# A change to a kernel

A Trainium2 kernel in raw Bass. Each change is traced through the code before it is run; then its result is given, and at the end why.

## The inputs

From the reference program:

~~~python
kernel_name = 'mk_decoder_preln_d1_seqx_r4_af5c03'
~~~

The reference program's inputs, by name, type and shape:

~~~text
x: float32 [8, 256, 512]
ctx_2048: float32 [8, 256, 512]
L0_attn_Wq: float32 [512, 512]
L0_attn_Wkv: float32 [512, 512]
L0_attn_Wo: float32 [512, 512]
L0_attn_bo: float32 [512]
L0_xattn_ssm_kernel: float32 [32, 512]
L0_xattn_D: float32 [32]
L0_ffn_gate_w: float32 [64, 512]
L0_ffn_e_bias: float32 [64]
L0_ffn_w1: float32 [64, 256, 512]
L0_ffn_w2: float32 [64, 512, 256]
L0_ffn_shared_up_w: float32 [1024, 512]
L0_ffn_shared_down_w: float32 [512, 1024]
~~~

## The kernel

This version passes the check below. Parts that the changes do not touch are left out, as marked.

~~~python
import numpy as np
from contextlib import ExitStack
import concourse.bass as bass
from concourse import mybir
P = 128
B, S, D = 8, 256, 512
T = B * S
NT = T // P
DC = D // P
H, KVH, HD = 16, 8, 32
NEG = -1e9
WIN, GLOB = 128, 64
QB = 3
SH, SD = 32, 8
NPAIR = 36
E, K, NG, TKG, CAP, I = 64, 6, 8, 4, 128, 256
SHD = 1024
ROWS = T + P
XW = D + E
EPS = 1e-5
NBANK = 8
class Fills:
    def __init__(self, before, names, times=1):
        self.before, self.at, per = list(before), {}, [0] * NBANK
        for name, bank in names:
            assert name not in self.at, name
            self.at[name] = (bank, per[bank])
            per[bank] += 1
        self.per = per
        self.after = [a + times * b for a, b in zip(before, per)]
    def bank(self, name):
        return self.at[name][0]
    def free(self, name, i=0):
        bank, n = self.at[name]
        return (self.before[bank] + n + 1) + i * self.per[bank]
    def drained(self, name, i=0):
        return self.free(name, i) + 1
    def all_drained(self, bank):
        return self.after[bank] + 1
    def filled(self, name, i=0):
        bank, n = self.at[name]
        return (self.before[bank] + n + 1) + i * self.per[bank]
def program(nc, a, out):
    f32, u32 = mybir.dt.float32, mybir.dt.uint32
    ALU, ACT, AX = mybir.AluOpType, mybir.ActivationFunctionType, mybir.AxisListType
    V, G, A, TE = nc.vector, nc.gpsimd, nc.scalar, nc.tensor
    ds = bass.ds
    toep = nc.dram_tensor("toeplitz_rows", (SH, P + D), f32, kind="Internal").ap()
    xrows = nc.dram_tensor("token_rows", (ROWS, XW), f32, kind="Internal").ap()
    acc = [nc.dram_tensor(f"routed_sum{k}", (ROWS, D), f32, kind="Internal").ap() for k in range(2)]
    ctx = ExitStack()
    with ctx:
        def sb(name, shape, dt=f32):
            return ctx.enter_context(nc.sbuf_tensor(name, shape, dt))
        def sem(name):
            return ctx.enter_context(nc.semaphore(name))
        X = sb("residual", [P, NT, D])
        QT2 = sb("features_T", [P, DC, T])
        x3T = QT2
        ident = sb("ident", [P, P])
        stats1 = sb("stats1", [P, 4, 6])
# ... lines 62 to 68 left out
        zeros = sb("zeros", [P, D])
        kpad = sb("padded_kernels", [SH, P + D])
        dcol = sb("skip_gain", [SH, 1])
        idxU = sb("slot_rows_u32", [P, E + 8], u32)
        idxg = sb("gather_rows", [P, 8], u32)
        idxs = sb("scatter_rows", [P, 2], u32)
        AREA = 34400
        arena = sb("arena", [P, AREA])
        place = [0]
        def carve(shape, at=None, rows=P):
            n = int(np.prod(shape))
            if at is not None:
                place[0] = at
            v = arena[0:rows, place[0]:place[0] + n]
            place[0] += n
            assert place[0] <= AREA, place[0]
            if len(shape) > 1:
                names = "abcde"[:len(shape)]
                v = v.rearrange(f"p ({' '.join(names)}) -> p {' '.join(names)}",
                                **{c: s for c, s in zip(names, shape)})
            return v
# ... lines 90 to 106 left out
        prob = carve([2, KVH, QB, P])
        pT_at = place[0]
        pT = carve([KVH, QB, P])
        negmax = carve([2, KVH, QB])
        rowsum = carve([2, KVH, QB])
        rinv = carve([2, KVH, QB])
        osb = carve([QB, D // 2])
        oT = carve([4, S])
        inv_s = carve([64])
        asum = carve([4])
        edec = carve([4])
        cgate = carve([3])
        tq = carve([3, D], at=pT_at)
        tk = carve([3, D // 2])
        NTR = 4
        O2 = carve([DC, B, S], at=0)
        tring = carve([NTR, D])
        cring = carve([NTR, DC * B, 12])
        kvb = carve([2, DC * B, NPAIR])
        qx = carve([2, DC * B, 12])
        prodb = carve([DC * B, 8, 8])
        assert place[0] <= 18944
        NW = 4
        wring = carve([NW, 2048], at=16896)
        suT = carve([DC, SHD])
        sdT = carve([SHD // P, D])
        gwT = carve([DC, E])
        ebias = carve([E])
        tri = carve([64])
        x3 = carve([2, D], at=8192)
        W = carve([NT, E])
        t1 = carve([NT, E])
        t2 = carve([NT, E])
        t3 = carve([NT, E])
        t4 = carve([NT, E])
        t5 = carve([NT, E])
        g1 = carve([NT, 8])
        g2 = carve([NT, 8])
        m8 = carve([NT, 8])
        cnt = carve([NT])
        assert place[0] <= 16896, place[0]
        rev = carve([T], at=12288, rows=E)
        key = carve([T], rows=E)
# ... lines 150 to 154 left out
        UE = 8
# ... lines 156 to 160 left out
        FG = 2
        fin = carve([2, 2, FG, D], at=0)
        ps = ctx.enter_context(nc.psum_tensor("ps", [P, NBANK, 512], f32))
        full = [sem(f"bank{k}_filled") for k in range(NBANK)]
        empt = [sem(f"bank{k}_drained") for k in range(NBANK)]
# ... lines 166 to 174 left out
        xln_ready = sem("xln_ready")
        bo_added = sem("bo_added")
        asum_ready = sem("asum_ready")
        edec_ready = sem("edec_ready")
        cgate_ready = sem("cgate_ready")
        tq_ready = sem("rope_cos_part_ready")
        rope_ready = sem("rope_ready")
        max_ready = sem("row_max_ready")
        prob_ready = sem("prob_ready")
        stats2_ready = sem("ln2_stats_ready")
        rstd2_ready = sem("ln2_rstd_ready")
        xl2_ready = sem("xl2_ready")
        head_loaded = [sem(f"head_slot{k}_loaded") for k in range(NTR)]
        kv_ready = sem("kv_products_ready")
        qx_ready = sem("q_cyclic_ready")
        ffnw_loaded = sem("ffn_weights_loaded")
        conv_filled = [sem(f"head_slot{k}_multiplied") for k in range(NTR)]
        conv_used = [sem(f"head_slot{k}_products_taken") for k in range(NTR)]
        conv_done = sem("heads_convolved")
        stats3_ready = sem("ln3_stats_ready")
        rstd3_ready = sem("ln3_rstd_ready")
        x3_ready = [sem(f"x3_slot{k}_ready") for k in range(2)]
        x3_written = [sem(f"x3_slot{k}_written") for k in range(2)]
        score_ready = sem("exp_logits_ready")
        sel_ready = sem("selection_ready")
        rev_ready = sem("token_keys_ready")
        gates_ready = sem("gates_ready")
        gates_written = sem("gates_written")
        idxf_ready = sem("slot_tokens_ready")
        idx_ready = sem("slot_rows_ready")
        hid_ready = sem("shared_hidden_ready")
        wexp_loaded = [sem(f"expert_weights_slot{k}_loaded") for k in range(NW)]
        xg_loaded = [sem(f"gathered_slot{k}_loaded") for k in range(UE)]
        hsq_ready = sem("expert_hidden_ready")
        y_filled = [sem(f"expert_out_slot{k}_filled") for k in range(UE)]
        y_ready = [sem(f"expert_rows{k}_ready") for k in range(2)]
        y_added = [sem(f"expert_rows{k}_added") for k in range(2)]
# ... lines 212 to 218 left out
        def rot(*fills):
            for f in fills:
                names.append((f, 4 + turn[0] % 4))
                turn[0] += 1
        def scores(b, c):
            names.extend(((("s", b, c, g), g) for g in range(4)))
# ... lines 225 to 232 left out
        scores(1, 1)
        rot(*[("pv", 0, q) for q in range(QB)])
        rot(*[("pT", 1, 0, q) for q in range(QB)])
        rot(("mean", 0), *[("oT", 0, c) for c in range(2)])
        rot(*[("pT", 1, 1, q) for q in range(QB)])
        rot(*[("wo", 0, h) for h in range(2)])
        rot(*[("pv", 1, q) for q in range(QB)])
        rot(("mean", 1), *[("oT", 1, c) for c in range(2)])
        rot(*[("wo", 1, h) for h in range(2)])
        ORDER_A = [x for x, _ in names]
        FA = Fills([0] * NBANK, names, 4)
        FQ = Fills(FA.after, [(("x2T", t), 4 + t % 4) for t in range(NT)])
        names = [(("o", t), t % 4) for t in range(NT)] + [(("x3T", t), t % 2) for t in range(NT)]
        names += [(("logit", 0), 2), (("logit", 1), 3)]
        names += [(("selT", q), 4 + q) for q in range(4)] + [(("idxT",), 7)]
        FC = Fills(FQ.after, names)
        names = []
        for c in range(4):
            names += [(("up", c, j), j % 4) for j in range(SHD // P)]
            names += [(("dn", c, j), 4 + j % 2) for j in range(4)]
        FS = Fills(FC.after, names)
        FE = Fills(FS.after, [(("xgT", s), s % 2) for s in range(UE)] + [(("h", s), 2 + s % 2) for s in range(UE)],
                   E // UE)
        block = ctx.enter_context(nc.Block())
        @block.sync
        def _(sp):
            for s in (*empt, *conv_used, *conv_filled, *y_filled, *y_ready, hsq_ready):
                sp.sem_inc(s, 1)
            sp.sem_inc(scatter_landed, 2)
            sp.sem_inc(x_loaded, 16)
            with sp.Fori(0, 4) as i:
                sp.wait_ge(x_loaded, i * 16 + 16)
                sp.dma_start(X[:, ds(i * 4, 4), :],
                             a["x"][ds(i * (4 * P), 4 * P), :].rearrange("(t p) d -> p t d", p=P)).then_inc(x_loaded, 16)
            sp.wait_ge(w_loaded, 16 * 6)
            sp.wait_ge(consts_ready, 1)
            for t in range(ROWS // P):
                for k in range(2):
                    sp.dma_start(acc[k][t * P:(t + 1) * P, :], zeros[:]).then_inc(zero_written, 16)
            sp.dma_start(xrows[T:ROWS, 0:D], zeros[:]).then_inc(zero_written, 16)
            sp.dma_start(xrows[T:ROWS, D:XW], zeros[:, 0:E]).then_inc(zero_written, 16)
            sp.wait_ge(xl2_ready, NT)
            for k in range(4, 8):
                sp.wait_ge(empt[k], FQ.all_drained(k))
            sp.wait_ge(toep_written, 16)
            toep_v = bass.AP(toep.tensor, 1, [[P + D, SH], [1, P], [1, D]])
            with sp.Fori(0, SH // NTR) as i:
                for s in range(NTR):
                    sp.wait_ge(conv_filled[s], i + 1)
                    sp.wait_ge(toep_written, 16)
                    sp.dma_start(tring[:, s:s + 1, :], toep_v[ds(i * NTR + s, 1), :, :].rearrange("h p d -> p h d"))\
                      .then_inc(head_loaded[s], 16)
                    sp.dma_start(cring[:, s, :, :].rearrange("p m i -> p (m i)"),
                                 a["ctxE"][ds((i * NTR + s) * P, P), :]).then_inc(head_loaded[s], 16)
            for t in range(NT):
                sp.wait_ge(x3_ready[t % 2], t // 2 + 1)
                sp.dma_start(xrows[t * P:(t + 1) * P, 0:D], x3[:, t % 2, :]).then_inc(x3_written[t % 2], 16)
            sp.wait_ge(gates_ready, 1)
            sp.dma_start(xrows[0:T, D:XW].rearrange("(t p) c -> p t c", p=P), W).then_inc(gates_written, 16)
            with sp.Fori(0, E // UE) as i:
                for s in range(UE):
                    sp.wait_ge(y_filled[(s - NW) % UE], i + (s // NW + 1))
                    sp.wait_ge(gates_ready, 1)
                    sp.dma_start(wring[:, s % NW, :], a["wexp"][ds((i * UE + s) * P, P), :])\
                      .then_inc(wexp_loaded[s % NW], 16)
            for k in range(2):
# ... lines 299 to 315 left out
        def _(pool):
# ... lines 317 to 323 left out
            G.affine_select(out=ident[:], in_=ident[:], compare_op=ALU.not_equal, fill=1.0, base=0,
                            pattern=[[-1, P]], channel_multiplier=1).then_inc(consts_ready, 1)
            pool.wait_ge(small_loaded, 32)
            G.tensor_tensor(kpad[:, P:P + 1], kpad[:, P:P + 1], dcol[:], ALU.add).then_inc(pad_ready, 1)
            pool.wait_ge(w_loaded, 16 * 6)
            with pool.Fori(0, 4) as i:
                pool.wait_ge(stats_ready, i + 1)
                G.tensor_tensor(rstd1[:], meanvar1[:, :, 1], eps[:, 0:4], ALU.add)
                G.drain()
                G.tensor_tensor(rstd1[:], rstd1[:], minus_half[:, 0:4], ALU.pow).then_inc(rstd_ready, 1)
                pool.wait_ge(xln_ready, i * 4 + 4)
                G.tensor_tensor(X[:, ds(i * 4, 4), :], X[:, ds(i * 4, 4), :],
                                bo.unsqueeze(1).broadcast_to((P, 4, D)), ALU.add).then_inc(bo_added, 1)
                for m in range(3):
                    cos = rope[:, min(m, 1), 0, :]
                    kfill = ("kmix",) if m == 0 else ("kv", m - 1)
                    pool.wait_ge(empt[FA.bank(kfill)], FA.drained(kfill, i))
                    pool.wait_ge(empt[FA.bank(("q", m))], FA.drained(("q", m), i))
                    G.tensor_tensor(tk[:, m, :].rearrange("p (h d) -> p h d", d=HD),
                                    ks[:, m, :].rearrange("p (h d) -> p h d", d=HD),
                                    cos.unsqueeze(1).broadcast_to((P, KVH, HD)), ALU.mult)
                    G.tensor_tensor(tq[:, m, :].rearrange("p (h d) -> p h d", d=HD),
                                    qs[:, m, :].rearrange("p (h d) -> p h d", d=HD),
                                    cos.unsqueeze(1).broadcast_to((P, H, HD)), ALU.mult).then_inc(tq_ready, 1)
            pool.wait_ge(stats2_ready, 1)
            G.tensor_tensor(rstd[:], meanvar[:, :, 1], eps[:], ALU.add)
            G.drain()
            G.tensor_tensor(rstd[:], rstd[:], minus_half[:], ALU.pow).then_inc(rstd2_ready, 1)
            qv = QT2[:].rearrange("p l (b s) -> p (l b) s", b=B)
            for k in range(4, 8):
                pool.wait_ge(empt[k], FQ.all_drained(k))
            with pool.Fori(0, SH // NTR) as i:
                for s in range(NTR):
                    h = i * NTR + s
                    pool.wait_ge(conv_used[(s + 2) % NTR], i + (s // 2 + 1))
                    G.tensor_copy(qx[:, s % 2, :, 0:SD], qv[:, :, ds(h * SD, SD)])
                    G.tensor_copy(qx[:, s % 2, :, SD:12], qv[:, :, ds(h * SD, 4)]).then_inc(qx_ready, 1)
                    pool.wait_ge(head_loaded[s], i * 32 + 32)
                    c = cring[:, s, :, :]
                    G.tensor_tensor(kvb[:, s % 2, :, 0:32].rearrange("p m (d i) -> p m d i", d=4),
                                    c[:, :, 0:SD].unsqueeze(2).broadcast_to((P, DC * B, 4, SD)),
                                    bass.AP(c.tensor, c.offset, [list(c.ap[0]), [12, DC * B], [1, 4], [1, SD]]),
                                    ALU.mult)
                    G.tensor_tensor(kvb[:, s % 2, :, 32:36], c[:, :, 0:4], c[:, :, 4:8], ALU.mult)\
                     .then_inc(kv_ready, 1)
            pool.wait_ge(stats3_ready, 1)
            G.tensor_tensor(rstd[:], meanvar[:, :, 1], eps[:], ALU.add)
            G.drain()
            G.tensor_tensor(rstd[:], rstd[:], minus_half[:], ALU.pow).then_inc(rstd3_ready, 1)
            pool.wait_ge(sel_ready, 1)
            G.iota(rev, [[-1, T]], base=T, channel_multiplier=0, allow_small_or_imprecise_dtypes=True)
            G.iota(slotno, [[1, P]], base=0, channel_multiplier=0, allow_small_or_imprecise_dtypes=True)\
             .then_inc(rev_ready, 1)
            for c in range(4):
                for j in range(SHD // P):
                    pool.wait_ge(empt[FS.bank(("up", c, j))], FS.drained(("up", c, j)))
                    G.tensor_tensor(hid[:, c % 2, j, :], hid[:, c % 2, j, :], hid[:, c % 2, j, :], ALU.mult)\
                     .then_inc(hid_ready, 1)
            for k in range(2):
                pool.wait_ge(x3_written[k], 16 * (NT // 2))
            pool.wait_ge(gates_written, 16)
            pool.wait_ge(zero_written, 16 * (2 * (ROWS // P) + 2))
            pool.wait_ge(idx_ready, 1)
            def gather(s):
                pool.indirect_dma_start(xg[:, s, :], None, xrows, bass.IndirectOffsetOnAxis(ap=idxg[:, s:s + 1], axis=0))\
                    .then_inc(xg_loaded[s], 16)
            def scatter(s, i):
                pool.wait_ge(y_ready[s % 2], i * (UE // 2) + (s // 2 + 2))
                pool.sem_inc(scatters_begun, 1)
                pool.indirect_dma_start(acc[s % 2], bass.IndirectOffsetOnAxis(ap=idxs[:, s % 2:s % 2 + 1], axis=0),
                                        ysb[:, s % 2, :], None, compute_op=ALU.add).then_inc(y_added[s % 2], 16)
            def landed(s, i):
                pool.wait_ge(y_added[s % 2], i * (8 * UE) + (16 * (s // 2) + 16))
                pool.sem_inc(scatter_landed, 1)
            last = E // UE - 1
            for s in range(UE):
                gather(s)
            scatter(0, 0)
            with pool.Fori(0, last) as i:
                for s in range(UE):
                    scatter((s + 1) % UE, i + (s + 1) // UE)
# ... lines 405 to 411 left out
        def _(act):
            def load(dst, name, s):
                act.dma_start(dst, a[name]).then_inc(s, 16)
            load(wq, "wq", w_loaded)
            load(kpad[:, P:], "kern", small_loaded)
# ... lines 417 to 421 left out
            load(wo, "wo", w_loaded)
            act.wait_ge(pad_ready, 1)
            act.dma_start(toep[:], kpad[:]).then_inc(toep_written, 16)
            def evacuate(fills, name, i, dst, src, scale=None):
                bank = fills.bank(name)
                act.wait_ge(full[bank], fills.filled(name, i))
                kw = {} if scale is None else {"scale": scale}
                A.activation(dst, src, ACT.Copy, **kw).then_inc(empt[bank], 1)
            def quad(bank, rows=P):
                return ps[0:rows, bank, :].rearrange("p (c t) -> p c t", c=4)
            def exps(b, c, i):
                act.wait_ge(max_ready, i * 4 + 2 * b + c + 1)
                for g in range(4):
                    for q in range(QB):
                        k = 4 * c + g
                        ins = A.activation(prob[:, b, k, q, :], prob[:, b, k, q, :], ACT.Exp,
                                           bias=negmax[:, b, k, q:q + 1], scale=1.0,
                                           accum_out=rowsum[:, b, k, q:q + 1])
                ins.then_inc(prob_ready, 1)
            def probs_T(b, c, q, i):
                name = ("pT", b, c, q)
                evacuate(FA, name, i, pT[:, 4 * c:4 * c + 4, q, :], quad(FA.bank(name)))
            def attended_T(b, i):
                for c in range(2):
                    name = ("oT", b, c)
                    evacuate(FA, name, i,
                             oT[:, 2 * c:2 * c + 2, 64:S].rearrange("p r (q t) -> p q r t", q=QB),
                             ps[:, FA.bank(name), 0:3 * P].rearrange("p (q r t) -> p q r t", q=QB, r=2))
            with act.Fori(0, 4) as i:
                for u in range(4):
                    name = ("xT", u)
                    src = quad(FA.bank(name))
                    if u == 2:
                        act.wait_ge(full[FA.bank(name)], FA.filled(name, i))
                        A.activation(xlnT[:, :, 1, 64:P], src[:, :, 0:64], ACT.Copy)
                        A.activation(xlnT[:, :, 1, 0:64], src[:, :, 64:P], ACT.Copy).then_inc(empt[FA.bank(name)], 1)
                    else:
                        evacuate(FA, name, i, xlnT[:, :, {0: 0, 1: 2, 3: 3}[u], :], src)
                act.wait_ge(asum_ready, i + 1)
                A.activation(edec, asum, ACT.Exp, scale=-1.0).then_inc(edec_ready, 1)
                act.wait_ge(cgate_ready, i + 1)
                for m in range(3):
                    evacuate(FA, ("q", m), i, qs[:, m, :], ps[:, FA.bank(("q", m)), :], scale=cgate[:, m:m + 1])
# ... lines 465 to 468 left out
                bank = FA.bank(("kT", 0))
                act.wait_ge(full[bank], FA.filled(("kT", 0), i))
                for b in range(2):
                    A.activation(kT[:, b, :, 0:64],
                                 ps[:, bank, 0:2 * P].rearrange("p (c t) -> p c t", c=2)[:, :, b * 64:b * 64 + 64],
                                 ACT.Copy)
                A.activation(kT[:, 0, :, 64:192], ps[:, bank, 2 * P:4 * P].rearrange("p (c t) -> p c t", c=2),
                             ACT.Copy).then_inc(empt[bank], 1)
                evacuate(FA, ("kT", 1), i, kT[:, 1, :, 64:192],
                         ps[:, FA.bank(("kT", 1)), 0:2 * P].rearrange("p (c t) -> p c t", c=2))
# ... lines 479 to 482 left out
                exps(1, 0, i)
                probs_T(0, 1, 0, i)
                probs_T(0, 1, 2, i)
                exps(1, 1, i)
                probs_T(1, 0, 0, i)
                probs_T(1, 0, 2, i)
                attended_T(0, i)
                probs_T(1, 1, 0, i)
                probs_T(1, 1, 2, i)
                attended_T(1, i)
            for t in range(NT):
                name = ("x2T", t)
                evacuate(FQ, name, 0, QT2[:, :, t * P:(t + 1) * P], quad(FQ.bank(name)))
            load(suT, "suT", ffnw_loaded)
            load(sdT, "sdT", ffnw_loaded)
            load(gwT, "gwT", ffnw_loaded)
            load(ebias, "ebias", ffnw_loaded)
            load(tri, "tri", ffnw_loaded)
            for t in range(NT):
                name = ("x3T", t)
                evacuate(FC, name, 0, x3T[:, :, t * P:(t + 1) * P], quad(FC.bank(name)))
            for k in range(2):
                act.wait_ge(full[2 + k], FC.filled(("logit", k)))
                A.activation(t1[:, 8 * k:8 * k + 8, :], ps[:, 2 + k, :].rearrange("p (t e) -> p t e", e=E),
                             ACT.Exp, scale=-1.0).then_inc(empt[2 + k], 1)
            for c in range(4):
                for j in range(SHD // P):
                    bank = FS.bank(("up", c, j))
                    if c >= 2 and j == 0:
                        act.wait_ge(full[FS.bank(("dn", c - 2, 3))], FS.filled(("dn", c - 2, 3)))
                    act.wait_ge(full[bank], FS.filled(("up", c, j)))
                    A.activation(hid[:, c % 2, j, :], ps[:, bank, :], ACT.Relu).then_inc(empt[bank], 1)
            with act.Fori(0, E // UE) as i:
                for s in range(UE):
                    evacuate(FE, ("xgT", s), i, xgT[:, s % 2, :, :], quad(FE.bank(("xgT", s))))
                    bank = FE.bank(("h", s))
                    act.wait_ge(full[bank], FE.filled(("h", s), i))
                    act.wait_ge(hsq_ready, i * UE + max(s, 1))
                    A.activation(hrel[:, s % 2, :, :].rearrange("p c t -> p (c t)"), ps[:, bank, 0:2 * P], ACT.Relu)\
                     .then_inc(empt[bank], 1)
        @block.vector
        def _(dve):
            def heads(v):
                return v.rearrange("p (h d) -> p h d", d=HD)
            def scores_out(b, c, i):
                for g in range(4):
                    bank = FA.bank(("s", b, c, g))
                    dve.wait_ge(full[bank], FA.filled(("s", b, c, g), i))
                    V.scalar_tensor_tensor(prob[:, b, 4 * c + g, :, :].rearrange("p q k -> p (q k)"),
                                           ps[:, bank, 0:QB * P], 1.0 / np.sqrt(HD).astype(np.float32).item(),
                                           bias[:, 4 * c + g, :, :].rearrange("p q k -> p (q k)"),
                                           op0=ALU.mult, op1=ALU.add).then_inc(empt[bank], 1)
                V.drain()
                V.tensor_reduce(negmax[:, b, 4 * c:4 * c + 4, :], prob[:, b, 4 * c:4 * c + 4, :, :],
                                axis=AX.X, op=ALU.max, negate=True).then_inc(max_ready, 1)
            def probs_T(b, c, i):
                name = ("pT", b, c, 1)
                bank = FA.bank(name)
                dve.wait_ge(full[bank], FA.filled(name, i))
                V.tensor_copy(pT[:, 4 * c:4 * c + 4, 1, :], ps[:, bank, :].rearrange("p (g t) -> p g t", g=4))\
                 .then_inc(empt[bank], 1)
            def inverse_sums(b, i):
                dve.wait_ge(prob_ready, i * 4 + 2 * b + 2)
                V.reciprocal(rinv[:, b, :, :], rowsum[:, b, :, :])
                V.drain()
            def attended(b, i):
                for q in range(QB):
                    bank = FA.bank(("pv", b, q))
                    dve.wait_ge(full[bank], FA.filled(("pv", b, q), i))
                    V.tensor_tensor(heads(osb[:, q, :]), heads(ps[:, bank, 0:D // 2]),
                                    rinv[:, b, :, q:q + 1].broadcast_to((P, KVH, HD)), ALU.mult)\
                     .then_inc(empt[bank], 1)
            def mean_rows(b, i):
                bank = FA.bank(("mean", b))
                dve.wait_ge(full[bank], FA.filled(("mean", b), i))
                V.tensor_copy(oT[:, :, 0:64].rearrange("p (c r) t -> p c r t", c=2),
                              ps[:, bank, 0:P].rearrange("p (c t) -> p c t", c=2).unsqueeze(2)
                              .broadcast_to((P, 2, 2, 64))).then_inc(empt[bank], 1)
            def project(b, i):
                for h in range(2):
                    bank = FA.bank(("wo", b, h))
                    if b == 0 and h == 0:
                        dve.wait_ge(bo_added, i + 1)
                    dve.wait_ge(full[bank], FA.filled(("wo", b, h), i))
                    xt = X[:, ds(i * 4 + (2 * b + h), 1), :].rearrange("p t d -> p (t d)")
                    V.tensor_tensor(xt, xt, ps[:, bank, :], ALU.add).then_inc(empt[bank], 1)
                V.drain()
                for h in range(2):
                    V.bn_stats(stats[:, ds(i * 4 + (2 * b + h), 1), :].rearrange("p t d -> p (t d)"),
                               X[:, ds(i * 4 + (2 * b + h), 1), :].rearrange("p t d -> p (t d)"))
            dve.wait_ge(w_loaded, 16 * 6)
            with dve.Fori(0, 4) as i:
                dve.wait_ge(x_loaded, i * 16 + 32)
                for u in range(4):
                    V.bn_stats(stats1[:, u, :], X[:, ds(i * 4 + u, 1), :].rearrange("p t d -> p (t d)"))
                V.drain()
                for u in range(4):
# ... lines 580 to 582 left out
                for u in range(4):
                    V.tensor_scalar(xln[:, u, :], X[:, ds(i * 4 + u, 1), :].rearrange("p t d -> p (t d)"),
                                    meanvar1[:, u, 0:1], rstd1[:, u:u + 1], ALU.subtract, ALU.mult)\
                     .then_inc(xln_ready, 1)
                V.drain()
                V.tensor_reduce(asum, xln, axis=AX.X, op=ALU.add, apply_absolute_value=True).then_inc(asum_ready, 1)
                dve.wait_ge(edec_ready, i + 1)
                V.tensor_scalar(edec, edec, 1.0, None, ALU.add)
# ... lines 591 to 610 left out
                for m in range(3):
# ... lines 612 to 615 left out
                    for src, dst, n in ((ks, kr, KVH), (qs, qr, H)):
                        for lo, hi in ((0, 16), (16, 0)):
                            V.tensor_tensor(heads(dst[:, m, :])[:, :, lo:lo + 16], heads(src[:, m, :])[:, :, hi:hi + 16],
                                            sin[:, lo:lo + 16].unsqueeze(1).broadcast_to((P, n, 16)), ALU.mult)
                    V.drain()
                    dve.wait_ge(tq_ready, i * 3 + m + 1)
# ... lines 622 to 631 left out
                probs_T(1, 0, i)
                mean_rows(0, i)
                probs_T(1, 1, i)
                project(0, i)
                inverse_sums(1, i)
                attended(1, i)
                mean_rows(1, i)
                project(1, i)
            V.drain()
            for t in range(NT):
                ins = V.bn_aggr(meanvar[:, t, :], stats[:, t, :])
            ins.then_inc(stats2_ready, 1)
            dve.wait_ge(rstd2_ready, 1)
            for t in range(NT):
                if t >= 4:
                    dve.wait_ge(full[FQ.bank(("x2T", t - 4))], FQ.filled(("x2T", t - 4)))
                V.tensor_scalar(xl2[:, t % 4, :], X[:, t, :], meanvar[:, t, 0:1], rstd[:, t:t + 1],
                                ALU.subtract, ALU.mult).then_inc(xl2_ready, 1)
            pr = prodb.rearrange("p (l b) j k -> p l b j k", l=DC)
            with dve.Fori(0, SH // NTR) as i:
                for s in range(NTR):
                    k0 = 4 * (s % 2)
                    dve.wait_ge(conv_filled[s], i + 2)
                    dve.wait_ge(qx_ready, i * NTR + s + 1)
                    y = ps[:, k0:k0 + DC, 0:B * NPAIR].rearrange("p l (b n) -> p l b n", n=NPAIR)
                    q = qx[:, s % 2, :, :].rearrange("p (l b) j -> p l b j", l=DC)
                    for d in range(4):
                        V.tensor_tensor(pr[:, :, :, :, d], y[:, :, :, 8 * d:8 * d + 8], q[:, :, :, d:d + 8], ALU.mult)
                        if d:
                            V.tensor_tensor(pr[:, :, :, d:8, 3 + d], y[:, :, :, 8 * d:8 * d + 8 - d],
                                            q[:, :, :, 0:8 - d], ALU.mult)
                            V.tensor_tensor(pr[:, :, :, 0:d, 3 + d], y[:, :, :, 8 * d + 8 - d:8 * d + 8],
                                            q[:, :, :, 8 - d:8], ALU.mult)
                    V.tensor_tensor(pr[:, :, :, 0:4, 7], y[:, :, :, 32:36], q[:, :, :, 4:8], ALU.mult)
                    V.tensor_tensor(pr[:, :, :, 4:8, 7], y[:, :, :, 32:36], q[:, :, :, 0:4], ALU.mult)\
                     .then_inc(conv_used[s], 1)
                    V.drain()
                    V.tensor_reduce(O2.rearrange("p l b s -> p (l b) s")[:, :, ds((i * NTR + s) * SD, SD)],
                                    prodb, axis=AX.X, op=ALU.add).then_inc(conv_done, 1)
                    V.drain()
            for t in range(NT):
                bank = FC.bank(("o", t))
                dve.wait_ge(full[bank], FC.filled(("o", t)))
                V.tensor_tensor(X[:, t, :], X[:, t, :], ps[:, bank, :], ALU.add).then_inc(empt[bank], 1)
                V.drain()
                V.bn_stats(stats[:, t, :], X[:, t, :])
            V.drain()
            for t in range(NT):
                ins = V.bn_aggr(meanvar[:, t, :], stats[:, t, :])
            ins.then_inc(stats3_ready, 1)
            dve.wait_ge(rstd3_ready, 1)
            for t in range(NT):
                if t >= 2:
                    dve.wait_ge(full[FC.bank(("x3T", t - 2))], FC.filled(("x3T", t - 2)))
                    dve.wait_ge(x3_written[t % 2], 16 * (t // 2))
                V.tensor_scalar(x3[:, t % 2, :], X[:, t, :], meanvar[:, t, 0:1], rstd[:, t:t + 1],
                                ALU.subtract, ALU.mult).then_inc(x3_ready[t % 2], 1)
            dve.wait_ge(ffnw_loaded, 16 * 5)
            for k in range(2):
# ... lines 691 to 734 left out
            V.drain()
            V.tensor_tensor(t4, t4, tri.unsqueeze(1).broadcast_to(tile64), ALU.mult)
            V.drain()
            V.tensor_tensor(t3, t3, t4, ALU.add)
            V.drain()
            V.tensor_reduce(g2, gt3, axis=AX.X, op=ALU.add)
            V.drain()
            V.tensor_scalar(g2, g2, TKG - 0.5, None, ALU.is_lt)
            V.drain()
            V.tensor_scalar(g1, g2, 1e30, -1e30, ALU.mult, ALU.add)
            V.tensor_tensor(t3.rearrange("p t (g e) -> p (t g) e", e=8), v,
                            g2.rearrange("p t g -> p (t g)").unsqueeze(2).broadcast_to((P, NP8, 8)), ALU.mult)
            V.drain()
            V.tensor_tensor(t3.rearrange("p t (g e) -> p (t g) e", e=8), t3.rearrange("p t (g e) -> p (t g) e", e=8),
# ... lines 749 to 756 left out
            V.drain()
            V.tensor_reduce(cnt, t4, axis=AX.X, op=ALU.add)
            V.tensor_tensor_scan(t2.rearrange("p t e -> p (t e)"), W.rearrange("p t e -> p (t e)"), flat5, 0.0,
                                 ALU.mult, ALU.add)
            V.drain()
            V.tensor_scalar(cnt, cnt, -1.0, K + 0.5, ALU.mult, ALU.add)
            V.drain()
            V.tensor_tensor(t2, t2, cnt.unsqueeze(2).broadcast_to(tile64), ALU.is_lt)
            V.drain()
            V.tensor_tensor(t2, t2, t5, ALU.mult)
            V.drain()
            V.tensor_tensor(t2, t2, t4, ALU.add).then_inc(sel_ready, 1)
            V.drain()
            V.tensor_tensor(W, t2, t1, ALU.mult)
            V.drain()
            V.tensor_reduce(cnt, W, axis=AX.X, op=ALU.add)
            V.drain()
            V.tensor_scalar(cnt, cnt, 1e-20, None, ALU.add)
            V.drain()
            V.reciprocal(cnt, cnt)
            V.drain()
            V.tensor_tensor(W, W, cnt.unsqueeze(2).broadcast_to(tile64), ALU.mult)
            V.drain()
            V.tensor_scalar(W, W, 2.5, None, ALU.mult).then_inc(gates_ready, 1)
            V.drain()
            dve.wait_ge(rev_ready, 1)
            for q in range(4):
                bank = FC.bank(("selT", q))
                dve.wait_ge(full[bank], FC.filled(("selT", q)))
                V.tensor_tensor(key[:, q * 512:(q + 1) * 512], ps[0:E, bank, :], rev[:, q * 512:(q + 1) * 512],
                                ALU.mult).then_inc(empt[bank], 1)
            V.drain()
            def best_keys(lo, hi):
                for r in range(lo, hi):
                    V.max(kvals[:, 8 * r:8 * r + 8], key)
                    V.drain()
                    if r < CAP // 8 - 1:
                        V.match_replace(key, kvals[:, 8 * r:8 * r + 8], key, 0.0)
                        V.drain()
            def shared_out(c):
                for j in range(4):
                    bank = FS.bank(("dn", c, j))
                    dve.wait_ge(full[bank], FS.filled(("dn", c, j)))
                    V.tensor_tensor(X[:, 4 * c + j, :], X[:, 4 * c + j, :], ps[:, bank, :], ALU.add)\
                     .then_inc(empt[bank], 1)
# ... lines 802 to 840 left out
        def _(pe):
            def fill(fills, name, i=0):
                bank = fills.bank(name)
                pe.wait_ge(empt[bank], fills.free(name, i))
                return bank
            def product(out_ap, pairs):
                for n, (lhsT, rhs) in enumerate(pairs):
                    ins = TE.matmul(out_ap, lhsT, rhs, start=(n == 0), stop=(n == len(pairs) - 1))
                return ins
            def probs_T(b, c, i):
                pe.wait_ge(prob_ready, i * 4 + 2 * b + c + 1)
                for q in range(QB):
                    bank = fill(FA, ("pT", b, c, q), i)
                    for g in range(4):
                        ins = TE.transpose(ps[:, bank, g * P:(g + 1) * P], prob[:, b, 4 * c + g, q, :], ident[:])
                    ins.then_inc(full[bank], 1)
            def scores(b, c, i):
                for g in range(4):
                    bank = fill(FA, ("s", b, c, g), i)
                    rows = slice(32 * g, 32 * g + 32)
                    for q in range(QB):
                        m, half = (0, b) if q == 0 else (1 + b, q - 1)
                        keys = (kT[rows, b, c, 64:192],
                                kT[rows, b, c, :].rearrange("p (n t) -> p n t", t=64)[:, 0:3:2, :],
                                kT[rows, b, c, 0:P])[q]
                        ins = TE.matmul(ps[:, bank, q * P:(q + 1) * P],
                                        qT[rows, m, half, 2 * c:2 * c + 2, :], keys, start=True, stop=True)
                    ins.then_inc(full[bank], 1)
            def attend(b, i):
                for c in range(2):
                    for q in range(QB):
                        name = ("pT", b, c, q)
                        pe.wait_ge(empt[FA.bank(name)], FA.drained(name, i))
                for q in range(QB):
                    bank = fill(FA, ("pv", b, q), i)
                    for k in range(KVH):
                        ins = TE.matmul(ps[:, bank, k * HD:(k + 1) * HD], pT[:, k, q, :],
                                        vkey[:, b, q, k * HD:(k + 1) * HD], start=True, stop=True)
                    ins.then_inc(full[bank], 1)
            def mean_rows(b, i):
                bank = fill(FA, ("mean", b), i)
                for c in range(2):
                    ins = product(ps[:, bank, c * 64:(c + 1) * 64],
                                  [(vlo[:, b, c * P:(c + 1) * P], inv_s), (vkey[:, b, 0, c * P:(c + 1) * P], inv_s)])
                ins.then_inc(full[bank], 1)
            def attended_T(b, i):
                for q in range(QB):
                    name = ("pv", b, q)
                    pe.wait_ge(empt[FA.bank(name)], FA.drained(name, i))
                for c in range(2):
                    bank = fill(FA, ("oT", b, c), i)
                    for q in range(QB):
                        ins = TE.transpose(ps[:, bank, q * P:(q + 1) * P], osb[:, q, c * P:(c + 1) * P], ident[:])
                    ins.then_inc(full[bank], 1)
            def project(b, i):
                for name in (("mean", b), ("oT", b, 0), ("oT", b, 1)):
                    pe.wait_ge(empt[FA.bank(name)], FA.drained(name, i))
                for h in range(2):
                    bank = fill(FA, ("wo", b, h), i)
                    product(ps[:, bank, :], [(oT[:, k, h * P:(h + 1) * P], wo[:, k, :]) for k in range(4)])\
                        .then_inc(full[bank], 1)
            pe.wait_ge(consts_ready, 1)
            pe.wait_ge(w_loaded, 16 * 6)
            with pe.Fori(0, 4) as i:
                for u in range(4):
                    pe.wait_ge(xln_ready, i * 4 + u + 1)
# ... lines 907 to 960 left out
            for t in range(NT):
                pe.wait_ge(xl2_ready, t + 1)
                bank = fill(FQ, ("x2T", t))
                for c in range(DC):
                    ins = TE.transpose(ps[:, bank, c * P:(c + 1) * P], xl2[:, t % 4, c * P:(c + 1) * P], ident[:])
                ins.then_inc(full[bank], 1)
            for k in range(NBANK):
                pe.wait_ge(empt[k], FQ.all_drained(k))
            with pe.Fori(0, SH // NTR) as i:
                for s in range(NTR):
                    pe.wait_ge(head_loaded[s], i * 32 + 32)
                    pe.wait_ge(kv_ready, i * NTR + s + 1)
                    pe.wait_ge(conv_used[(s + 2) % NTR], i + (s // 2 + 1))
                    for lt in range(DC):
                        ins = product(ps[:, 4 * (s % 2) + lt, 0:B * NPAIR],
                                      [(tring[:, s, (lt - mt) * P:(lt - mt + 1) * P],
                                        kvb[:, s % 2, mt * B:(mt + 1) * B, :].rearrange("p b n -> p (b n)"))
                                       for mt in range(lt + 1)])
                    ins.then_inc(conv_filled[s], 1)
            pe.wait_ge(conv_done, SH)
            for t in range(NT):
                bank = fill(FC, ("o", t))
                at = (t % 2) * P
                for c in range(DC):
                    ins = TE.transpose(ps[:, bank, c * P:(c + 1) * P], O2[:, c, t // 2, at:at + P], ident[:])
                ins.then_inc(full[bank], 1)
            def logits(t):
                name = ("x3T", t)
                pe.wait_ge(empt[FC.bank(name)], FC.drained(name))
                bank = fill(FC, ("logit", t // 8))
                ins = product(ps[:, bank, (t % 8) * E:(t % 8 + 1) * E],
                              [(x3T[:, c, t * P:(t + 1) * P], gwT[:, c, :]) for c in range(DC)])
                if t % 8 == 7:
                    ins.then_inc(full[bank], 1)
            pe.wait_ge(ffnw_loaded, 16 * 5)
            for t in range(NT):
                pe.wait_ge(x3_ready[t % 2], t // 2 + 1)
                bank = fill(FC, ("x3T", t))
# ... lines 999 to 1004 left out
            def shared_up(c):
                for j in range(SHD // P):
                    bank = fill(FS, ("up", c, j))
                    product(ps[:, bank, :], [(suT[:, k, j * P:(j + 1) * P], x3T[:, k, c * 512:(c + 1) * 512])
                                             for k in range(DC)]).then_inc(full[bank], 1)
            def shared_down(c):
                pe.wait_ge(hid_ready, (c + 1) * (SHD // P))
                for j in range(4):
                    bank = fill(FS, ("dn", c, j))
                    product(ps[:, bank, :], [(hid[:, c % 2, k, j * P:(j + 1) * P], sdT[:, k, :])
                                             for k in range(SHD // P)]).then_inc(full[bank], 1)
# ... lines 1016 to 1032 left out
            def tokens_T(s, i):
                pe.wait_ge(xg_loaded[s], i * 16 + 16)
                bank = fill(FE, ("xgT", s), i)
                for c in range(DC):
                    ins = TE.transpose(ps[:, bank, c * P:(c + 1) * P], xg[:, s, c * P:(c + 1) * P], ident[:])
                ins.then_inc(full[bank], 1)
            def hidden(s, i):
                pe.wait_ge(empt[FE.bank(("xgT", s))], FE.drained(("xgT", s), i))
                pe.wait_ge(wexp_loaded[s % NW], i * (16 * UE // NW) + (16 * (s // NW) + 16))
                bank = fill(FE, ("h", s), i)
                for j in range(2):
                    ins = product(ps[:, bank, j * P:(j + 1) * P],
                                  [(wring[:, s % NW, c * I + j * P:c * I + (j + 1) * P], xgT[:, s % 2, c, :])
                                   for c in range(DC)])
                ins.then_inc(full[bank], 1)
            def outputs(s, i):
                pe.wait_ge(hsq_ready, i * UE + (s + 2))
                pe.wait_ge(y_ready[s % 2], i * (UE // 2) + (s // 2 + 1))
                product(ps[:, 4 + s % 2, :], [(hsq[:, s % 2, j, :], wring[:, s % NW, DC * I + j * D:DC * I + (j + 1) * D])
                                              for j in range(2)]).then_inc(y_filled[s], 1)
            for k in (4, 5):
                pe.wait_ge(empt[k], FS.all_drained(k))
            tokens_T(0, 0)
            tokens_T(1, 0)
            hidden(0, 0)
            last = E // UE - 1
            with pe.Fori(0, last) as i:
                for s in range(UE):
                    tokens_T((s + 2) % UE, i + (s + 2) // UE)
# ... lines 1062 to 1069 left out
def constants():
# ... lines 1071 to 1088 left out
    tri = np.tile((np.arange(8)[None, :] < np.arange(8)[:, None]).astype(f).reshape(1, 64), (P, 1))
    return rope, bias, tri
def kernel(x, ctx_2048, L0_attn_Wq, L0_attn_Wkv, L0_attn_Wo, L0_attn_bo, L0_xattn_ssm_kernel, L0_xattn_D,
# ... lines 1092 to 1094 left out
    C = np.ascontiguousarray
# ... lines 1096 to 1116 left out
    aps = {n: nc.dram_tensor(n, v.shape, mybir.dt.from_np(v.dtype), kind="ExternalInput").ap()
           for n, v in arrays.items()}
    out = nc.dram_tensor("out", (T, D), mybir.dt.float32, kind="ExternalOutput").ap()
# ... lines 1120 to 1123 left out
~~~

## The check

Each version is built for the chip and then run in the instruction-level simulator with its race detector on. The run must end, and the outputs must be finite and agree with the reference within bounds. A version can fail by a data race, a semaphore race, a deadlock, NaN or inf, wrong values, a read of memory that it has not written, or a refusal by the build. The simulator fills memory that was never written with NaN and refuses most reads of bytes that still belong to an earlier tile.

## Change 1, to the kernel above

~~~diff
--- before.py
+++ after.py
@@ -124,8 +124,9 @@
         cring = carve([NTR, DC * B, 12])
         kvb = carve([2, DC * B, NPAIR])
         qx = carve([2, DC * B, 12])
-        prodb = carve([DC * B, 8, 8])
-        assert place[0] <= 18944
+        prodb = carve([2, DC * B, 8, 8])
+        halfsum = carve([2, 2 * B, 8, 4])
+        assert place[0] <= 25088
         NW = 4
         wring = carve([NW, 2048], at=16896)
         suT = carve([DC, SHD])
@@ -190,6 +191,7 @@
         ffnw_loaded = sem("ffn_weights_loaded")
         conv_filled = [sem(f"head_slot{k}_multiplied") for k in range(NTR)]
         conv_used = [sem(f"head_slot{k}_products_taken") for k in range(NTR)]
+        half_ready = sem("head_half_sums_ready")
         conv_done = sem("heads_convolved")
         stats3_ready = sem("ln3_stats_ready")
         rstd3_ready = sem("ln3_rstd_ready")
@@ -259,6 +261,7 @@
             for s in (*empt, *conv_used, *conv_filled, *y_filled, *y_ready, hsq_ready):
                 sp.sem_inc(s, 1)
             sp.sem_inc(scatter_landed, 2)
+            sp.sem_inc(conv_done, 2)
             sp.sem_inc(x_loaded, 16)
             with sp.Fori(0, 4) as i:
                 sp.wait_ge(x_loaded, i * 16 + 16)
@@ -349,16 +352,15 @@
             G.tensor_tensor(rstd[:], meanvar[:, :, 1], eps[:], ALU.add)
             G.drain()
             G.tensor_tensor(rstd[:], rstd[:], minus_half[:], ALU.pow).then_inc(rstd2_ready, 1)
-            qv = QT2[:].rearrange("p l (b s) -> p (l b) s", b=B)
-            for k in range(4, 8):
-                pool.wait_ge(empt[k], FQ.all_drained(k))
+            def half_sums(s, i):
+                pool.wait_ge(conv_used[s], i + 2)
+                pv = prodb[:, s % 2, 2 * B:, :, :].rearrange("p m j k -> p (m j) k")
+                G.tensor_tensor(halfsum[:, s % 2].rearrange("p m j k -> p (m j) k"), pv[:, :, 0:4], pv[:, :, 4:8],
+                                ALU.add).then_inc(half_ready, 1)
             with pool.Fori(0, SH // NTR) as i:
                 for s in range(NTR):
-                    h = i * NTR + s
-                    pool.wait_ge(conv_used[(s + 2) % NTR], i + (s // 2 + 1))
-                    G.tensor_copy(qx[:, s % 2, :, 0:SD], qv[:, :, ds(h * SD, SD)])
-                    G.tensor_copy(qx[:, s % 2, :, SD:12], qv[:, :, ds(h * SD, 4)]).then_inc(qx_ready, 1)
                     pool.wait_ge(head_loaded[s], i * 32 + 32)
+                    pool.wait_ge(conv_filled[(s + 2) % NTR], i + (s // 2 + 1))
                     c = cring[:, s, :, :]
                     G.tensor_tensor(kvb[:, s % 2, :, 0:32].rearrange("p m (d i) -> p m d i", d=4),
                                     c[:, :, 0:SD].unsqueeze(2).broadcast_to((P, DC * B, 4, SD)),
@@ -366,6 +368,9 @@
                                     ALU.mult)
                     G.tensor_tensor(kvb[:, s % 2, :, 32:36], c[:, :, 0:4], c[:, :, 4:8], ALU.mult)\
                      .then_inc(kv_ready, 1)
+                    if s:
+                        half_sums(s - 1, i)
+                half_sums(NTR - 1, i)
             pool.wait_ge(stats3_ready, 1)
             G.tensor_tensor(rstd[:], meanvar[:, :, 1], eps[:], ALU.add)
             G.drain()
@@ -498,6 +503,13 @@
             load(gwT, "gwT", ffnw_loaded)
             load(ebias, "ebias", ffnw_loaded)
             load(tri, "tri", ffnw_loaded)
+            qv = QT2[:].rearrange("p l (b s) -> p (l b) s", b=B)
+            with act.Fori(0, SH // NTR) as i:
+                for s in range(NTR):
+                    h = i * NTR + s
+                    act.wait_ge(conv_used[(s + 2) % NTR], i + (s // 2 + 1))
+                    A.activation(qx[:, s % 2, :, 0:SD], qv[:, :, ds(h * SD, SD)], ACT.Copy)
+                    A.activation(qx[:, s % 2, :, SD:12], qv[:, :, ds(h * SD, 4)], ACT.Copy).then_inc(qx_ready, 1)
             for t in range(NT):
                 name = ("x3T", t)
                 evacuate(FC, name, 0, x3T[:, :, t * P:(t + 1) * P], quad(FC.bank(name)))
@@ -647,28 +659,36 @@
                     dve.wait_ge(full[FQ.bank(("x2T", t - 4))], FQ.filled(("x2T", t - 4)))
                 V.tensor_scalar(xl2[:, t % 4, :], X[:, t, :], meanvar[:, t, 0:1], rstd[:, t:t + 1],
                                 ALU.subtract, ALU.mult).then_inc(xl2_ready, 1)
-            pr = prodb.rearrange("p (l b) j k -> p l b j k", l=DC)
+            def head_products(s, i):
+                dve.wait_ge(conv_filled[s], i + 2)
+                dve.wait_ge(qx_ready, i * NTR + s + 1)
+                dve.wait_ge(conv_done, i * NTR + s + 1)
+                y = ps[:, 4 * (s % 2):4 * (s % 2) + DC, 0:B * NPAIR].rearrange("p l (b n) -> p l b n", n=NPAIR)
+                q = qx[:, s % 2, :, :].rearrange("p (l b) j -> p l b j", l=DC)
+                pr = prodb[:, s % 2].rearrange("p (l b) j k -> p l b j k", l=DC)
+                for d in range(4):
+                    V.tensor_tensor(pr[:, :, :, :, d], y[:, :, :, 8 * d:8 * d + 8], q[:, :, :, d:d + 8], ALU.mult)
+                    if d:
+                        V.tensor_tensor(pr[:, :, :, d:8, 3 + d], y[:, :, :, 8 * d:8 * d + 8 - d],
+                                        q[:, :, :, 0:8 - d], ALU.mult)
+                        V.tensor_tensor(pr[:, :, :, 0:d, 3 + d], y[:, :, :, 8 * d + 8 - d:8 * d + 8],
+                                        q[:, :, :, 8 - d:8], ALU.mult)
+                V.tensor_tensor(pr[:, :, :, 0:4, 7], y[:, :, :, 32:36], q[:, :, :, 4:8], ALU.mult)
+                V.tensor_tensor(pr[:, :, :, 4:8, 7], y[:, :, :, 32:36], q[:, :, :, 0:4], ALU.mult)\
+                 .then_inc(conv_used[s], 1)
+            def head_sums(s, i):
+                dve.wait_ge(conv_used[s], i + 2)
+                o = O2.rearrange("p l b s -> p (l b) s")[:, :, ds((i * NTR + s) * SD, SD)]
+                V.tensor_reduce(o[:, 0:2 * B, :], prodb[:, s % 2, 0:2 * B], axis=AX.X, op=ALU.add)
+                dve.wait_ge(half_ready, i * NTR + s + 1)
+                V.tensor_reduce(o[:, 2 * B:, :], halfsum[:, s % 2], axis=AX.X, op=ALU.add).then_inc(conv_done, 1)
             with dve.Fori(0, SH // NTR) as i:
-                for s in range(NTR):
-                    k0 = 4 * (s % 2)
-                    dve.wait_ge(conv_filled[s], i + 2)
-                    dve.wait_ge(qx_ready, i * NTR + s + 1)
-                    y = ps[:, k0:k0 + DC, 0:B * NPAIR].rearrange("p l (b n) -> p l b n", n=NPAIR)
-                    q = qx[:, s % 2, :, :].rearrange("p (l b) j -> p l b j", l=DC)
-                    for d in range(4):
-                        V.tensor_tensor(pr[:, :, :, :, d], y[:, :, :, 8 * d:8 * d + 8], q[:, :, :, d:d + 8], ALU.mult)
-                        if d:
-                            V.tensor_tensor(pr[:, :, :, d:8, 3 + d], y[:, :, :, 8 * d:8 * d + 8 - d],
-                                            q[:, :, :, 0:8 - d], ALU.mult)
-                            V.tensor_tensor(pr[:, :, :, 0:d, 3 + d], y[:, :, :, 8 * d + 8 - d:8 * d + 8],
-                                            q[:, :, :, 8 - d:8], ALU.mult)
-                    V.tensor_tensor(pr[:, :, :, 0:4, 7], y[:, :, :, 32:36], q[:, :, :, 4:8], ALU.mult)
-                    V.tensor_tensor(pr[:, :, :, 4:8, 7], y[:, :, :, 32:36], q[:, :, :, 0:4], ALU.mult)\
-                     .then_inc(conv_used[s], 1)
-                    V.drain()
-                    V.tensor_reduce(O2.rearrange("p l b s -> p (l b) s")[:, :, ds((i * NTR + s) * SD, SD)],
-                                    prodb, axis=AX.X, op=ALU.add).then_inc(conv_done, 1)
-                    V.drain()
+                head_products(0, i)
+                for s in range(1, NTR):
+                    head_products(s, i)
+                    head_sums(s - 1, i)
+                head_sums(NTR - 1, i)
+            V.drain()
             for t in range(NT):
                 bank = FC.bank(("o", t))
                 dve.wait_ge(full[bank], FC.filled(("o", t)))
@@ -977,7 +997,7 @@
                                         kvb[:, s % 2, mt * B:(mt + 1) * B, :].rearrange("p b n -> p (b n)"))
                                        for mt in range(lt + 1)])
                     ins.then_inc(conv_filled[s], 1)
-            pe.wait_ge(conv_done, SH)
+            pe.wait_ge(conv_done, SH + 2)
             for t in range(NT):
                 bank = fill(FC, ("o", t))
                 at = (t % 2) * P
~~~

### Trace

1. Hunks in order.
 - Arena: `prodb` gains a leading 2; `halfsum` `[2, 2 * B, 8, 4]` is new; the assert moves to 25088.
 - Semaphores: `half_ready` is new; `sp` adds 2 to `conv_done`.
 - Pool: the qx copies and the `empt[4..7]` waits go. kvb now waits on `conv_filled`, and `half_sums` reads prodb and writes halfsum.
 - Activation queue: a loop copies QT2 into qx and increments `qx_ready`.
 - Vector: products and sums are split and skewed by one head, with self-waits in place of drains.
 - PE: the final wait becomes `conv_done >= SH + 2`.

2. Space, in floats. O2 is 0..8192, tring ..10240, cring ..11776, kvb ..14080, qx ..14848, prodb ..18944 (4096), halfsum ..19968 (1024). The assert holds. wring is 16896..25088 and suT starts at 25088. Do the early `load(suT...)` DMAs touch halfsum? No, they start at 25088. wring is loaded only after `gates_ready`, which follows `stats3_ready` and hence `conv_done`. The overlap closes in time.

3. Older tenants of 16896..19968. DVE writes prodb only after `conv_filled[s] >= i + 2`. PE reaches that after its attention work and after `FQ.all_drained(k)` on every bank. halfsum follows `conv_used`, later still. The attention and xl2 readers are finished by then.

4. `conv_done`: 2 at the start. Head h waits for h+1: head 0 needs 1, head 1 needs 2, head 2 needs 3 (head 0 summed), head 17 needs 18 (16 sums, heads 0..15), head 31 needs 32 (heads 0..29). prodb slot h%2 was last used by head h-2, and its sum is exactly the one covered. That sum also waited on `half_ready`, so Pool's read is covered. PE needs 34 = 2 + 32. The counts agree. The sp increment is a single one, and head 0's wait places it before DVE's own increments, so no unordered mix of the two meets one wait.

5. halfsum reuse: Pool for head h waits `conv_used[s] >= i + 2`. That increment follows head h's wait for the sums of h-2, the last reader of the slot. Values: i=0, s=0 gives 2 (initial 1 plus one); i=7 gives 9. `half_ready` counts one per head and is awaited as h+1. Closed.

6. kvb reuse: Pool waits `conv_filled[(s + 2) % NTR] >= i + (s // 2 + 1)`. At i=0, s=2 that is slot 0 at 2, so PE has finished head 0. At i=3, s=1 it is slot 3 at 4, head 11 finished, while the current head is 13. Correct. Are the removed `empt[4..7]` waits missed by kvb? `head_loaded[0] >= 32` comes from DMAs that sp issued after the same drained waits, so the first kvb write is ordered.

7. Deadlock? Pool issues kv(0), kv(1), half(0), kv(2), half(1), kv(3), half(2), half(3). DVE issues P0, P1, S0, P2, S1, P3, S2, S3. P1 needs kv(1), already issued before half(0). S0 needs half(0), which needs only P0. P2 needs kv(2), which needs PE head 0. S3 needs half(3), which needs P3. Next trip, kv(0) needs PE head 2. No cycle. The copies for head h need only the products of head h-2.

8. DVE sums: the reduction of prodb comes after `dve.wait_ge(conv_used[s], i + 2)`, carried by the last product of that head. Earlier products run on a strict FIFO queue, and the wait is on a completion increment. The second reduction waits on `half_ready`. O2 for PE is covered by `conv_done`. Arithmetic: Pool adds k 0..3 to k 4..7 for rows 16..31, then DVE sums four; rows 0..15 sum eight. Same total within rounding. Shapes 128x4 agree, all operands are in SBUF, so Pool is legal.

9. New Activation-queue copies, destination side: qx slot s%2 waits `conv_used[(s + 2) % NTR] >= i + (s // 2 + 1)`. At i=0, s=2 that is slot 0 at 2; at i=1, s=0 it is slot 2 at 2, head 2 consumed. The reader of head h-2 is done. Was the qx area free for the first write? ACT had waited for all x2T fills, so the attention stage and the transposes are behind it.

10. Source side: who writes QT2, and what orders it before the read? The writer is `evacuate(FQ, name, 0, QT2[:, :, t * P:(t + 1) * P], ...)` on the same engine, with `.then_inc(empt[bank], 1)`. The reader is `A.activation(qx[:, s % 2, :, 0:SD], qv[:, :, ds(h * SD, SD)], ACT.Copy)`. The old reader, Pool, waited `empt[k] >= FQ.all_drained(k)` for k 4..7. The change removes that, and nothing on ACT replaces it.

11. Which columns at head 0? b*256 + 0..7 for b = 0..7, that is tiles 0, 2, ..., 14. Tile t and tile t+4 share a bank; PE's fill of t+4 waits for the drain of t, and ACT waits for that fill. Tiles 0..11 are thereby ordered before ACT's later work. Tiles 12..15 have no successor fill that ACT waits on, so the writes of tiles 12 and 14 remain uncovered.

12. Does the wait in front cover them? At i=0, s=0 it is `conv_used[2] >= 1`, met by sp's initial `sp.sem_inc(s, 1)`. At s=1 it is `conv_used[3] >= 1`, likewise. Neither says anything about ACT's completions. The five `load(...)` calls between issue DMAs and have no wait. From s=2 on, `conv_used[0] >= 2` comes from DVE after PE's `all_drained` waits, so heads 2..31 are ordered. Heads 0 and 1 are not.

13. Does same-queue order suffice? The Trainium skill's page on VectorE states that a same-engine read-after-write with no semaphore can be read stale, gives a ScalarE case too (an accumulator output used as the next op's scale), and says AWS's compiler treats such a pair as needing a semaphore. FIFO issue is not completion. For tile 14 only the evacuation of tile 15 lies between writer and first reader. That page also says one intervening DVE op removed the measured staleness, so the values may well be right, but it supplies no ordering for ScalarE. The kernel puts `V.drain()`, `G.drain()` or a wait between dependent pairs in the printed Vector and Pool code. The printed earlier ACT code has no pair that reads its own unawaited output.

14. Remaining places: ACT's later x3T writes into QT2 follow its own reads and PE fills that come after `conv_done`. Copy with fp32 operands in SBUF is legal. `V.drain()` after the loop stays before the bn work.

15. Weighing: counters, slots, space and progress all close. The one open item is ACT reading b = 6 and 7 of QT2 for heads 0 and 1, just after its own evacuations of tiles 12 and 14, with no drain and no wait for those writes. This ordering gap exists on every schedule, so a detector that does not take queue order as completion would report it at head 0. The remaining doubt is whether it accepts same-engine order on ScalarE. The forecast is a data race on QT2.

Verdict before the run: it fails with a data race (chance of passing: 30 in 100).

### Result

The version failed with a data race.

~~~text
RaceCondition: Single-core race (core 0)
READ(features_T) without proper synchronization with prior op WRITE(features_T) which is Activation instruction #330, but this READ is only synchronized with Activation instructions through #329.
Prior Instruction I-964 : ACT Activation wait:S[bank4_filled]>=48 out=[dt.float32@features_T_set+1536:[[8192, 128], [2048, 4], [1, 128]]] in=[dt.float32@ps_set+2048:[[4096, 128], [1, 512]], 0, 1, 0] func=ActivationFunctionType.Copy  update:S[bank4_drained]++1
Current Instruction I-992 : ACT Activation out=[dt.float32@arena_set+14080:[[34400, 128], [12, 32], [1, 8]]] in=[dt.float32@features_T_set:R[Activation_tmp_990][[8192, 128], [256, 32], [1, 8]], 0, 1, 0] func=ActivationFunctionType.Copy 
~~~

## Trying a fix

Steps 10 to 12 found this. I-964 is the evacuation of tile 12 (offset 1536 = 12 * 128), Activation #330; I-992 is the first qx copy, covered only through #329, tile 11. The copies need the `empt[4..7]` waits that Pool lost.

~~~diff
--- before.py
+++ after.py
@@ -504,4 +504,6 @@
             load(ebias, "ebias", ffnw_loaded)
             load(tri, "tri", ffnw_loaded)
+            for k in range(4, 8):
+                act.wait_ge(empt[k], FQ.all_drained(k))
             qv = QT2[:].rearrange("p l (b s) -> p (l b) s", b=B)
             with act.Fori(0, SH // NTR) as i:
~~~

The last drain of each of banks 4 to 7 is counted before the first copy, so tiles 12 to 15 are complete too. All those evacuations stand earlier on the same queue, so the waits can be met, and the next drains of these banks come only after the convolution. No count or space changes. What remains is a second fault hidden behind the first, in the split sums or the enlarged arena areas; their recounted orders close. Chance of passing: 88 in 100.

The patched version passed the check.

The pass confirms that the completion of the last `x2T` drains was the missing order; the patched version was not run on a chip. The patch cures the fault. For heads 0 and 1, banks 4 and 6 would have been enough, because batches 6 and 7 read tiles 12 and 14 there. The waits on banks 5 and 7 add a little order. Nothing of the change is given up, and the printed lines show no other place to mend.

## Why change 1 failed

The deciding rule, from the message, is that, TensorE's matmuls aside, issue order on one engine is not completion: a later instruction on the same queue may read only what a counted increment, or a drain, has shown to be finished. Before the change, Pool's `pool.wait_ge(empt[k], FQ.all_drained(k))` supplied that count for the read of `QT2`.

Harm on a chip is unclear. The VectorE page measures stale same-engine reads, ScalarE accumulator to scale included, but one intervening DVE op removed them. Here the evacuations of tiles 13 to 15 come between tile 12 and the first copy.

The trace in hindsight. The forecast was right, and steps 10 to 12 decided it; they hold. Recounted and right: qx at 14080, halfsum ending at 19968, head 17 needing 18, PE needing 34, slot 3 at 4 meaning head 11. Steps 3 and 9 lean on left-out carve and attention lines when they call the reused areas free. The result settles step 15's doubt: the checker does not accept ScalarE queue order as completion. The patched version adds only the four waits on ACT, so the counters, slots and kvb ordering held in that run.

To carry over. When a copy moves onto the engine that produced its source, check whether a completion wait or drain covers the last writes; the bank ring orders the tiles only up to the last one whose bank is refilled and awaited later, and a wait that the priming increment alone can meet shows nothing of the engines' earlier writes.
